# A change to a kernel

A Trainium2 kernel in raw Bass. Each change is traced through the code before it is run; then its result is given, and at the end why.

## The inputs

From the reference program:

~~~python
kernel_name = 'mk_perceiver_d1_seqx_r8_b6b185'
~~~

The reference program's inputs, by name, type and shape:

~~~text
x: float32 [16, 32, 512]
ctx_4096: float32 [16, 512, 512]
L0_xattn_W_lin1: float32 [64, 256]
L0_xattn_b_lin1: float32 [64]
L0_xattn_W_lin2: float32 [64, 256]
L0_xattn_b_lin2: float32 [64]
L0_xattn_W_conv1: float32 [32, 64]
L0_xattn_W_conv2: float32 [64, 64]
L0_xattn_W_conv3: float32 [32, 128]
L0_attn_norm_w: float32 [512]
L0_attn_in_proj_w: float32 [18560, 512]
L0_attn_conv_w: float32 [10240, 4]
L0_attn_conv_b: float32 [10240]
L0_attn_dt_bias: float32 [128]
L0_attn_A_log: float32 [128]
L0_attn_Dp: float32 [128]
L0_attn_gnorm_w: float32 [8192]
L0_attn_out_proj_w: float32 [512, 8192]
L0_ffn_w1q: float32 [1376, 128]
L0_ffn_a1: float32 [2, 512]
L0_ffn_b1: float32 [1376, 2]
L0_ffn_w3q: float32 [1376, 128]
L0_ffn_a3: float32 [2, 512]
L0_ffn_b3: float32 [1376, 2]
L0_ffn_w2q: float32 [512, 344]
L0_ffn_a2: float32 [2, 1376]
L0_ffn_b2: float32 [512, 2]
~~~

## The kernel

This version passes the check below. Parts that the changes do not touch are left out, as marked.

~~~python
from contextlib import ExitStack
import concourse.bass as bass
from concourse import mybir
F32 = mybir.dt.float32
F16 = mybir.dt.float16
BF16 = mybir.dt.bfloat16
I32 = mybir.dt.int32
ALU = mybir.AluOpType
ACT = mybir.ActivationFunctionType
X = mybir.AxisListType.X
B, S, D = 16, 32, 512
N = D
C = S
NT = N // 128
M = 4
K = 10
HALF = K // 2
BITS = 10
LEAD = HALF
PTS = 3
SUBS = 15
GROUPS = 12
GP = PTS * SUBS
PADN = GP * GROUPS
NSUB = (N - LEAD) // PTS + 2
GC = 32 * SUBS
RES = 3
RUNS = (0, 0, LEAD), (LEAD + 1, LEAD, N)
EXT = (LEAD + 1) * K + N + HALF - 1
# ... lines 30 to 33 left out
TOK = B * S
TT = TOK // 128
DT = D // 128
# ... lines 37 to 65 left out
def chain(eng, sem):
    count = [0]
    def link(ins):
        count[0] += 1
        ins.then_inc(sem, 1)
        eng.wait_ge(sem, count[0])
        return ins
    return link
def norm_and_keys(nc, io, scratch, mv_key, st_key, keys_in, weights, latn, fixed):
    with ExitStack() as ctx:
# ... lines 76 to 78 left out
        def sem(name):
            used.append(ctx.enter_context(nc.semaphore(name)))
            return used[-1]
# ... lines 82 to 94 left out
        P64 = B * N // 128
        A = sb("A", [128, 4, 3, P64], I32)
# ... lines 97 to 118 left out
        q_out = sem("q_out")
# ... lines 120 to 134 left out
        def load_keys(eng, m):
            for r in range(2):
                row = scratch["pk"][m, 2 * r:2 * r + 2, :].rearrange("(r h) (b n) -> r (h b) n", h=2, b=B)
                for tile, at in ((mv_key, 32 * m + r), (st_key, 32 * m + 2 + r)):
                    eng.dma_start(tile[at:at + 1, :, :, 0:N].rearrange("r h b n -> r (h b) n"), row).then_inc(keys_in, 16)
        @block.sync
        def _(sp):
# ... lines 142 to 149 left out
            sp.dma_start(scratch["q"], ci[:, :]).then_inc(q_out, 16)
            sp.wait_ge(q_out, 16)
# ... lines 152 to 199 left out
        def _(dve):
# ... lines 201 to 207 left out
            link(v.tensor_tensor(d, cmax, cmin, ALU.subtract))
# ... lines 209 to 211 left out
            for whole, high, low in ((d, dh, dl), (s, sh, sl)):
                link(v.tensor_scalar(high.bitcast(I32), whole.bitcast(I32), -4096, None, ALU.bitwise_and))
                link(v.tensor_tensor(low, whole, high, ALU.subtract))
            link(v.tensor_tensor(t0, sh, dh, ALU.mult))
            link(v.tensor_scalar(e, t0, -1.0, 1023.0, ALU.mult, ALU.add))
            for a, b in ((sh, dl), (sl, dh), (sl, dl)):
                link(v.tensor_tensor(t1, a, b, ALU.mult))
                link(v.tensor_tensor(e, e, t1, ALU.subtract))
            link(v.tensor_tensor(t1, e, r, ALU.mult))
            link(v.tensor_tensor(s, s, t1, ALU.add))
            link(v.tensor_scalar(cv[:, :], co[:, :], cmin, s, ALU.subtract, ALU.mult))
# ... lines 223 to 225 left out
            link(v.tensor_tensor(cf[:, :], cf[:, :], cg[:, :], ALU.subtract))
# ... lines 227 to 236 left out
            for t in range(4):
                last = v.tensor_scalar(latn[:, t, :], lat[:, t, :], mv[:, t, 0:1], rstd[:, t:t + 1],
                                       ALU.subtract, ALU.mult)
# ... lines 240 to 272 left out
            flat = A[:, :, :, :].rearrange("p m k i -> p (m k i)")
            flat2 = A2[:, :, :, :].rearrange("p m k i -> p (m k i)")
            for shift, mask in ((16, 0x030000FF), (8, 0x0300F00F), (4, 0x030C30C3), (2, 0x09249249)):
                link(v.scalar_tensor_tensor(flat2, flat, shift, flat, ALU.logical_shift_left, ALU.bitwise_or))
                link(v.tensor_scalar(flat, flat2, mask, None, ALU.bitwise_and))
# ... lines 278 to 289 left out
            for l, W in enumerate(weights):
# ... lines 291 to 299 left out
                link(v.tensor_tensor(copies[:, C:2 * C], both[:, l, :], coarse[:, l, :], ALU.subtract))
# ... lines 301 to 307 left out
def ranks(nc, io, scratch, rank, mv_key, st_key, keys_in):
    with ExitStack() as ctx:
# ... lines 310 to 312 left out
        def sem(name):
            used.append(ctx.enter_context(nc.semaphore(name)))
            return used[-1]
        sign = sb("sign", [128, 4, N], F16)
        less = sb("less", [128, 4, N], F16)
        tally = sb("tally", [128, 2, B, NT])
# ... lines 319 to 327 left out
        def _(pe):
# ... lines 329 to 331 left out
            for b in range(B):
# ... lines 333 to 345 left out
        def _(dve):
            v = nc.vector
            with dve.Fori(0, B) as b:
                for t in range(NT):
                    for m in (1, 3):
                        dve.wait_ge(compared, b * (M * NT) + (t * M + m + 1))
                        dve.wait_ge(counted, b * (2 * NT) + (2 * t + m // 2 + 1))
                        v.tensor_scalar(less[:, (2 * t + m // 2) % 4, :], diff[:, t % 2, m, :], 0.0, 0.0, ALU.is_lt,
                                        ALU.add, accum_out=rank[:, bass.ds(b + m * B, 1), t]).then_inc(counted, 1)
            dve.wait_ge(signed, B * 2 * NT + 4)
            v.tensor_scalar(rank[:, :, :].rearrange("p (a c) t -> p a c t", a=2)[:, :, 0:B, :], tally[:, :, :, :],
                            -0.5, (N - 1) / 2.0, ALU.mult, ALU.add).then_inc(scaled, 1)
        @block.scalar
        def _(act):
            with act.Fori(0, B) as b:
# ... lines 361 to 364 left out
                        nc.scalar.activation(sign[:, (2 * t + m // 2) % 4, :], diff[:, t % 2, m, :], ACT.Sign,
                                             accum_out=tally[:, m // 2, bass.ds(b, 1), t]).then_inc(signed, 1)
def inverse_root(v, link, out, var, root, tmp):
    link(v.reciprocal(out, root))
    link(v.tensor_tensor(tmp, out, out, ALU.mult))
    link(v.tensor_tensor(tmp, tmp, var, ALU.mult))
    link(v.tensor_scalar(tmp, tmp, -0.5, 1.5, ALU.mult, ALU.add))
    return link(v.tensor_tensor(out, out, tmp, ALU.mult))
def split16(v, link, high, low, whole):
    link(v.tensor_copy(high, whole))
    return link(v.tensor_tensor(low, whole, high, ALU.subtract))
def steps(eng, step, T, U):
    for s in list(range(U)):
        step(s % U, lambda lag, s=s: (s - lag, (s - lag) // U) if 0 <= s - lag < T else None)
    with eng.Fori(1, T // U) as i:
        for k in range(U):
            step(k, lambda lag, k=k: (i * U + (k - lag), i + (k - lag) // U))
    for s in range(T, T + U):
        step(s % U, lambda lag, s=s: (s - lag, (s - lag) // U) if 0 <= s - lag < T else None)
def gather_windows(nc, io, scratch, layer, O, feats, runs, perm, rank, fixed):
    with ExitStack() as ctx:
        def sb(name, shape, dt=F32):
            return ctx.enter_context(nc.sbuf_tensor(name + layer, shape, dt))
        used = []
        def sem(name):
            used.append(ctx.enter_context(nc.semaphore(name + "_gw" + layer)))
            return used[-1]
        H2 = EXT // 2
        ident, rep, place = (fixed[name] for name in ("ident", "rep", "place"))
        fb = sb("fb", [32, 2, N])
        t16 = sb("t16", [128, 2, NT * C], F16)
        l16 = sb("l16", [128, 2, NT * C], F16)
        onehot = sb("onehot", [128, 2, M * NT, EXT], F16)
        apart = sb("apart", [128, 3, EXT], F16)
        minus_rank = sb("minus_rank", [128, M * B, NT])
        unit = sb("unit_g", [128, 1])
        ext = sb("ext", [128, 4, EXT])
        cen = sb("cen", [128, 4, PADN])
        cen16 = sb("cen16", [128, 4, PADN], F16)
        QT = sb("QT", [128, 4, GROUPS, GC], F16)
        ptok = ctx.enter_context(nc.psum_tensor("ptok" + layer, [128, 2, 512], F32))
        pcen = ctx.enter_context(nc.psum_tensor("pcen" + layer, [128, 2, 512], F32))
        pext = ctx.enter_context(nc.psum_tensor("pext" + layer, [128, 2, 2, 512], F32))
        zeroed = sem("zeroed")
        f_in = [sem("f_in0"), sem("f_in1")]
        f_used = sem("f_used")
        tokens_out = sem("tokens_out")
        t16_ready = sem("t16_ready")
        l16_ready = sem("l16_ready")
        hot_ready = sem("hot_ready")
        rank_turned = sem("rank_turned")
        apart_ready = sem("apart_ready")
        late_hot = sem("late_hot")
        gathered = sem("gathered")
# ... lines 419 to 424 stand in the diff
        LATE = M * NT - HOT
        SL = 128 // O
        QO = 16 * (M + 2)
        ZEROS = 6
        ctx.callback(clear, nc, used)
        block = ctx.enter_context(nc.Block())
        def rows(tile, k, at, *dims):
            one = tile[:, k, at:at + 1]
# ... lines 433 to 438 stand in the diff
            c16 = scratch["c16"].rearrange("(m c) (s a x) -> m s c a x", m=2, s=SL, x=PADN)
            a = bass.ds(r * (4 // SL) + k // SL, 1)
            eng.dma_start(c16[m, k % SL][:, a, :].rearrange("c a x -> c (a x)"),
                          cen16[m * C:(m + 1) * C, k, :]).then_inc(q_out[k], 16)
        def store_windows(eng, k, r, m):
            q16 = scratch["q16"].rearrange("(c m) (e a g s x) -> m e s c a g x", m=M, e=SL // 2, g=GROUPS, s=2, x=GC)
            a = bass.ds(r * (4 // SL) + k // SL, 1)
            eng.dma_start(q16[m, k % SL // 2, k % 2][:, a, :, :].rearrange("c a g x -> c (a g) x"),
                          QT[m * C:(m + 1) * C, k, :, :]).then_inc(q_out[k], 16)
        @block.sync
        def _(sp):
            def step(k, at):
                if at(0):
                    b, i = at(0)
                    sp.wait_ge(f_used, b + 1)
                    for s0, n0, n1 in runs:
                        sp.dma_start(fb[:, k % 2, n0:n1], feats[k * C:(k + 1) * C, bass.ds(i, 1), s0:s0 + n1 - n0]
                                     .rearrange("c b n -> c (b n)")).then_inc(f_in[k % 2], 16)
                if at(2):
                    (b, r), k2 = at(2), (k - 2) % 4
                    sp.wait_ge(cen_ready, b + 3)
                    for m in range(2):
                        store_centre(sp, k2, r, m)
                if at(3):
                    (b, r), k3 = at(3), (k - 3) % 4
                    sp.wait_ge(q_v, b * QV + 5 * QV)
                    for m in range(M // 2 if late(b) else M):
                        store_windows(sp, k3, r, m)
            steps(sp, step, B, 4)
            for k in range(4):
                sp.wait_ge(q_out[k], QO * (B // 4) + QO)
        @block.gpsimd
        def _(pool):
            for tile in (cen, cen16):
                nc.gpsimd.memset(tile[:, :, LEAD:LEAD + 1], 0.0).then_inc(zeroed, 1)
                nc.gpsimd.memset(tile[:, :, N + 1:PADN], 0.0).then_inc(zeroed, 1)
            turns = QT[:, :, :, :].rearrange("p k g x -> p k (g x)").rearrange("p k (w x) -> p k w x", x=32 * RES)
            nc.gpsimd.memset(turns[:, :, :, PTS * K * RES:], 0.0).then_inc(zeroed, 1)
            nc.gpsimd.memset(turns[:, :, NSUB // RES:, 0:PTS * K * RES], 0.0).then_inc(zeroed, 1)
# ... lines 478 to 483 stand in the diff
            v.memset(unit[:, :], 1.0).then_inc(rank_turned, 1)
            v.tensor_scalar(minus_rank[:, :, :], rank[:, :, :], -1.0, None, ALU.mult).then_inc(rank_turned, 1)
            dve.sem_inc(l16_ready, 2)
            dve.sem_inc(q_v, 4 * QV)
            def step(k, at):
                if at(0):
                    (b, _), h = at(0), k % 2
                    dve.wait_ge(gathered, b + 1)
                    if not first(b):
                        dve.wait_ge(t16_ready, b + 1)
                        v.tensor_tensor(l16[:, h, :], ptok[:, h, 0:NT * C], t16[:, h, :],
                                        ALU.subtract).then_inc(l16_ready, 1)
                    for mt in range(HOT):
                        if first(b) and mt == HOT // 2:
                            dve.wait_ge(t16_ready, b + 1)
                            v.tensor_tensor(l16[:, h, :], ptok[:, h, 0:NT * C], t16[:, h, :],
                                            ALU.subtract).then_inc(l16_ready, 1)
                        v.tensor_scalar(onehot[:, h, mt, :], place[:, :],
                                        rank[:, bass.ds(b + perm[mt // NT] * B, 1), mt % NT], None,
                                        ALU.is_equal).then_inc(hot_ready, 1)
                if at(1):
                    (b, i), k = at(1), (k - 1) % 4
                    dve.wait_ge(zeroed, ZEROS)
                    dve.wait_ge(ext_ready, b + 3)
# ... lines 508 to 519 stand in the diff
                                    rows(cen, k, 0, (1, PTS), (0, K), (PTS, 2)), ALU.subtract).then_inc(q_v, 1)
            steps(dve, step, B, 4)
        @block.tensor
        def _(pe):
            pe.sem_inc(f_used, 2)
            pe.sem_inc(gathered, 2)
            def step(k, at):
                if at(0):
                    (b, i), h = at(0), k % 2
                    pe.wait_ge(f_in[h], (i * 32 + 16 * (k // 2 + 1)) * len(runs))
                    pe.wait_ge(l16_ready, b + 1)
                    pe.wait_ge(cen_ready, b + 1)
                    for t in range(NT):
                        last = nc.tensor.matmul(ptok[:, h, t * C:(t + 1) * C], fb[:, h, t * 128:(t + 1) * 128],
                                                ident[:, :], start=True, stop=True)
                    last.then_inc(tokens_out, 1)
                    nc.tensor.matmul(pcen[:, h, 0:N], rep[:, :], fb[:, h, :], start=True, stop=True).then_inc(f_used, 1)
                if at(1):
                    (b, _), k = at(1), (k - 1) % 4
                    h = k % 2
                    pe.wait_ge(l16_ready, b + 3)
                    pe.wait_ge(hot_ready, b * HOT + HOT)
                    pe.wait_ge(late_hot, b * LATE + LATE)
                    pe.wait_ge(ext_ready, b + 1)
                    for e in range(2):
                        for n in range(2 * NT):
                            half, t = (t16, l16)[n // NT], n % NT
                            for m in range(M):
                                last = nc.tensor.matmul(pext[m * C:(m + 1) * C, h, e, 0:H2],
                                                        half[:, h, t * C:(t + 1) * C],
                                                        onehot[:, h, m * NT + t, e * H2:(e + 1) * H2],
                                                        start=n == 0, stop=n == 2 * NT - 1)
                    last.then_inc(gathered, 1)
            steps(pe, step, B, 4)
        @block.scalar
        def _(act):
            act.sem_inc(cen_ready, 2)
            act.sem_inc(ext_ready, 2)
            act.wait_ge(zeroed, ZEROS)
            act.wait_ge(rank_turned, 2)
            def distance(b, j):
                mt = HOT + j
                nc.scalar.activation(apart[:, j % 3, :], place[:, :], ACT.Abs,
                                     bias=minus_rank[:, bass.ds(b + perm[mt // NT] * B, 1), mt % NT])\
                    .then_inc(apart_ready, 1)
            def hots(b, h, j0, j1):
                if j0 == 0:
                    distance(b, 0)
                for j in range(j0, j1):
                    if j + 1 < LATE:
                        act.wait_ge(late_hot, b * LATE + max(j - 1, 0))
                        distance(b, j + 1)
                    act.wait_ge(apart_ready, b * LATE + (j + 1))
                    nc.scalar.activation(onehot[:, h, HOT + j, :], apart[:, j % 3, :], ACT.Relu, scale=-1.0,
                                         bias=unit[:, :]).then_inc(late_hot, 1)
            def step(k, at):
                if at(0):
# ... lines 577 to 582 left out
                    nc.scalar.activation(t16[:, h, :], ptok[:, h, 0:NT * C], ACT.Copy).then_inc(t16_ready, 1)
# ... lines 584 to 586 left out
                if at(1):
                    (b, _), k1 = at(1), (k - 1) % 4
                    act.wait_ge(gathered, b + 3)
                    act.wait_ge(q_v, b * QV + QV)
                    nc.scalar.activation(ext[:, k1, :].rearrange("p (e x) -> p e x", e=2), pext[:, k1 % 2, :, 0:H2],
                                         ACT.Copy).then_inc(ext_ready, 1)
                if at(0):
# ... lines 594 to 596 left out
                    act.wait_ge(q_out[k], i * QO + QO)
                    act.wait_ge(q_v, b * QV + QV)
                    for s0, n0, n1 in RUNS:
                        nc.scalar.activation(cen16[:, k, s0:s0 + n1 - n0], pcen[:, h, n0:n1], ACT.Copy)
                        last = nc.scalar.activation(cen[:, k, s0:s0 + n1 - n0], pcen[:, h, n0:n1], ACT.Copy)
                    last.then_inc(cen_ready, 1)
                if at(3) and late(at(3)[0]):
                    (b, r), k3 = at(3), (k - 3) % 4
                    act.wait_ge(q_v, b * QV + 5 * QV)
                    for m in range(M // 2, M):
                        store_windows(act, k3, r, m)
            steps(act, step, B, 4)
def window_attention(nc, io, scratch, layer, O, W, hmax, stat):
    T = B * GROUPS
# ... lines 611 to 616 left out
    BW = 32 * SEG
    PB = 512 // BW
    NBK = -(-SUBS // PB)
    with ExitStack() as ctx:
# ... lines 621 to 625 left out
        def sem(name):
            used.append(ctx.enter_context(nc.semaphore(name + "_wa" + layer)))
            return used[-1]
        maskL = sb("maskL", [128, 128], F16)
        maskR = sb("maskR", [128, GC], F16)
        QX = sb("QX", [128, NQ, SUBS // RES, 4, 32 * RES], F16)
# ... lines 632 to 639 left out
        A = sb("Ap", [128, ND, GC])
        AT = sb("AT", [128, NA, GC])
        Vs = sb("Vs", [128, RV, SUBS * O])
        Hs = sb("Hs", [128, 2, SUBS * PTS * K])
        junk = sb("junk", [128, 2, SUBS * PTS * K])
# ... lines 645 to 672 left out
        def blocks(p, at, width):
            flat = pQ[:, p, :, 0:PB * BW].rearrange("p c (s x) -> p c s x", x=BW)[:, :, :, at:at + width]
            if PB * BW < 512 or SUBS % PB == 0:
                return flat
# ... lines 677 to 681 left out
        def wide(k, c):
            return QM[:, k, c, :].rearrange("p (w x r) -> p w x r", x=32, r=RES)
        def column(c):
            return W["neigh_hi"][:, 32 * c - 32:32 * c].unsqueeze(1).unsqueeze(3).to_broadcast([128, SUBS // RES, 32, RES])
        def valid(tile):
            return tile.rearrange("p (s x) -> p s x", x=32)[:, :, 0:PTS * K]
        @block.sync
        def _(sp):
            q16 = scratch["q16"].rearrange("p (e q s x) -> p e q s x", e=SL // 2, s=2, x=GC)
            c16 = scratch["c16"].rearrange("p (s q x) -> p s q x", s=SL, x=GP)
            def step(k, at):
                if at(0) and k % 2 == 0:
# ... lines 694 to 699 left out
                    for h in range(4):
                        sp.dma_start(QX[32 * h:32 * h + 32, kq:kq + 2, :, h, :].rearrange("p g w x -> p (g w) x"),
                                     src[32 * h:32 * h + 32, :, :].rearrange("p g (w x) -> p (g w) x", w=SUBS // RES))\
                            .then_inc(q_in[kq // 2], 16)
                if at(4) and k % 2 == 0:
                    (t, r), k = at(4), (k - 4) % U
                    if isinstance(t, int) and t == 0:
# ... lines 707 to 713 left out
        def _(pe):
# ... lines 715 to 717 left out
            def scores(k, at):
                if at(0):
                    t, r = at(0)
                    p, kq = k % 2, k % NQ
                    if isinstance(t, int) and t < NQ:
                        pe.wait_ge(wide_ready if t < NQ // 2 else wide_late, (t % (NQ // 2) + 1) * (SEG - 1))
                    qx = [QX[:, kq, u // RES, :, :].rearrange("p h (x r) -> p (h x) r", r=RES)[:, :, u % RES] for u in range(SUBS)]
                    qm = [QM[:, kq, :, :].rearrange("p c (w x r) -> p c w x r", x=32, r=RES)[:, :, u // RES, :, u % RES]
# ... lines 726 to 741 left out
            def mix(k, at):
                if at(5) and (k - 5) % SL == SL - 1:
# ... lines 744 to 750 left out
                    for slot, half in strips:
                        at0 = slot * O + 32 * half
                        out = pH[at0:at0 + 32, p, 0:GC].rearrange("p (s x) -> p s x", x=32)[:, :, 0:PTS * K]\
                            .rearrange("p s (n j) -> p s n j", n=PTS)
                        ctr = CT[:, first + slot, :].rearrange("p (s n) -> p s n", n=PTS).unsqueeze(3)\
                            .to_broadcast([128, SUBS, PTS, K])
# ... lines 757 to 759 left out
                    for u in range(SUBS):
                        for slot, half in strips:
                            at0 = slot * O + 32 * half
                            last = nc.tensor.matmul(pH[at0:at0 + 32, p, 32 * u:32 * u + PTS * K],
                                                    Vs[:, first + slot, u * O + 32 * half:u * O + 32 * half + 32],
                                                    AT[:, (first + slot) % NA, 32 * u:32 * u + PTS * K],
# ... lines 766 to 772 left out
        def _(dve):
# ... lines 774 to 783 left out
            def step(k, at):
# ... lines 785 to 802 left out
                if at(6) and (k - 6) % SL == SL - 1:
# ... lines 804 to 807 left out
                    v.tensor_reduce(hmax[:, bass.ds(q * GP, GP)],
                                    Hs[:, p, :].rearrange("p (n j) -> p n j", j=K), X, ALU.max).then_inc(hmax_done, 1)
            steps(dve, step, T, U)
        @block.gpsimd
        def _(pool):
# ... lines 813 to 820 left out
            def step(k, at):
                if at(1):
# ... lines 823 to 825 left out
                    nc.gpsimd.tensor_tensor(valid(Dm[:, p, :]), valid(Sc[:, p, :]),
                                            mx[:, p, :].unsqueeze(2).to_broadcast([128, SUBS, PTS * K]),
                                            ALU.subtract).then_inc(shifted, 1)
                if at(3):
# ... lines 830 to 832 left out
                    nc.gpsimd.tensor_tensor(valid(A[:, p, :]), valid(E[:, p, :]),
                                            R[:, p, :].unsqueeze(2).to_broadcast([128, SUBS, PTS * K]),
# ... lines 835 to 837 left out
        def _(act):
            act.dma_start(maskL[:, :], io["maskL"]).then_inc(const_in, 16)
            act.dma_start(maskR[:, :], io["maskR"]).then_inc(const_in, 16)
            for k in range(NQ // 2, NQ):
                for c in range(1, SEG):
                    nc.scalar.activation(wide(k, c), column(c), ACT.Copy).then_inc(wide_late, 1)
# ... lines 844 to 848 left out
            def step(k, at):
                if at(1):
# ... lines 851 to 853 left out
                    nc.scalar.activation(like(Sc[:, (k - 1) % ND, :], 32, PTS * K), blocks(p, 0, PTS * K), ACT.Copy)\
                        .then_inc(scores_out, 1)
                if at(1):
# ... lines 857 to 859 left out
                    nc.scalar.activation(like(Vs[:, kv % RV, :], O, O), blocks(p, 32, O), ACT.Copy).then_inc(vs_ready, 1)
                if at(6) and (k - 6) % SL == SL - 1:
                    (t, r), k6 = at(6), (k - 6) % U
                    q, p = pack(r, k6), k6 // SL % 2
                    rows = pH[:, p, 0:GC].rearrange("p (s x) -> p s x", x=32)[:, :, 0:PTS * K]
                    act.wait_ge(mixed, q + 1 + RV // SL)
                    act.wait_ge(hmax_done, q + 1)
                    nc.scalar.activation(Hs[:, p, :].rearrange("p (s x) -> p s x", x=PTS * K), rows, ACT.Copy,
# ... lines 868 to 881 left out
def instance_scales(v, link, dve, A, W, stat, part, mean, var, root, scale, shift, tmp, var_ready, root_ready):
    amax, bias = W["amax"][:, :], W["bias"][:, :]
    link(v.tensor_reduce(part[:, :, :], stat[:, :, :].rearrange("p a (b g) -> p a b g", g=GROUPS), X, ALU.add))
    link(v.tensor_scalar(part[:, :, :], part[:, :, :], 1.0 / (N * K), None, ALU.mult))
    link(v.tensor_tensor(tmp[:, :], part[:, 0, :], part[:, 0, :], ALU.mult))
    link(v.tensor_tensor(var[:, :], part[:, 1, :], tmp[:, :], ALU.subtract))
# ... lines 888 to 895 left out
def instance_norm(nc, io, scratch, layer, O, W, hmax, stat, w, latn):
    A = B * O // 128
    with ExitStack() as ctx:
# ... lines 899 to 901 left out
        def sem(name):
            used.append(ctx.enter_context(nc.semaphore(name + "_in" + layer)))
            return used[-1]
# ... lines 905 to 937 left out
        def _(act):
# ... lines 939 to 945 left out
            for q in range(TT):
                act.wait_ge(joined, q + 1)
                nc.scalar.activation(latn[:, q, :], ph[:, q, :], ACT.Copy).then_inc(kept, 1)
# ... lines 949 to 965 left out
def join_features(nc, io, w, kept, f2, W, stat, x1, row):
    A = B * 2 * C // 128
# ... lines 968 to 972 left out
        def sem(name):
            used.append(ctx.enter_context(nc.semaphore(name)))
            return used[-1]
# ... lines 976 to 1090 left out
def cross_attention(nc, io, scratch, x1, row):
    with ExitStack() as ctx:
        def sb(name, shape, dt=F32):
            return ctx.enter_context(nc.sbuf_tensor(name, shape, dt))
        rank = sb("rank", [128, M * B, NT])
# ... lines 1096 to 1105 left out
        with ExitStack() as kctx:
            mv_key, st_key = (kctx.enter_context(nc.sbuf_tensor(n, [128, 2, B, N + 2], F16)) for n in ("mv_key", "st_key"))
# ... lines 1108 to 1119 left out
def row_norm(nc, v, link, act_sqrt, src, dst, st, mv, tmp):
# ... lines 1121 to 1126 left out
    for t in range(TT):
        link(v.tensor_scalar(dst[:, t, :], src[:, t, :], mv[:, t, 0:1], rstd[:, t:t + 1],
                             ALU.subtract, ALU.mult))
def mamba_prepare(nc, io, scratch, P):
    NB = 2 * GR
    LATE = TAPS - 1
    with ExitStack() as ctx:
# ... lines 1134 to 1136 left out
        def sem(name):
            used.append(ctx.enter_context(nc.semaphore(name)))
            return used[-1]
# ... lines 1140 to 1142 left out
        x1 = P["acc"]
        xin = sb("xin", [128, TT, D])
        hn = sb("hn", [128, TT, D])
        row = P["row"]
        nw = sb("nw", [128, DT])
        wdt = sb("wdt", [128, DT, 128])
# ... lines 1149 to 1154 left out
        W = sb("W_s", [128, 4, DT, 128])
        W16 = sb("W16_s", [128, 4, 2, DT, 128], F16)
        taps = sb("taps_s", [128, NB * 5])
        cv = sb("cv_s", [128, 2, B, S])
# ... lines 1159 to 1167 left out
        hT_ready = sem("hT_ready")
        h_high = sem("h_high")
# ... lines 1170 to 1175 left out
        one_ready = sem("one_ready")
        ln_ready = sem("ln_ready")
        dta_ready = sem("dta_ready")
        dta_turned = sem("dta_turned")
        parts_ready = sem("parts_ready")
        seg_ready = sem("seg_ready")
        decay_ready = sem("decay_ready")
        w_high = sem("w_high_s")
        w_split = sem("w_split_s")
        projected = sem("projected_s")
        tapped = sem("tapped_s")
        conved = sem("conved_s")
        silued = sem("silued_s")
        cb_ready = sem("cb_ready")
        cb_masked = sem("cb_masked")
        v_chain = sem("v_chain_p")
        ctx.callback(clear, nc, used)
        block = ctx.enter_context(nc.Block())
        def channel(t):
            return t // 2 + GR * (t % 2)
        @block.sync
        def _(sp):
            def weights(t):
                sp.dma_start(W[:, t % 4, :, :], io["in_proj"][2 * CT_ + channel(t)]).then_inc(t_in[t % 4], 16)
            sp.dma_start(ident[:, :], io["ident"]).then_inc(i_in, 16)
            for dst, src in ((nw[:, :], io["norm_w"]), (P["conv"][:, :], io["conv"]),
                             (wdt[:, :, :], io["in_proj"][2 * CT_ + 2 * GR]), (hp[:, :], io["head_par"])):
                sp.dma_start(dst, src).then_inc(w_in, 16)
            for t in range(4):
                weights(t)
            sp.dma_start(causal[:, :], io["causal"]).then_inc(l_in, 16)
            sp.dma_start(later[:, :, :], io["later"].bitcast(BF16)).then_inc(l_in, 16)
            for t in range(4, NB):
                sp.wait_ge(w_split, t - 3)
                weights(t)
        @block.scalar
        def _(act):
            def high(t):
                act.wait_ge(t_in[t % 4], 16 * (t // 4 + 1))
                if t >= 4:
                    act.wait_ge(projected, t - 3)
                nc.scalar.activation(W16[:, t % 4, 0, :, :], W[:, t % 4, :, :], ACT.Copy, scale=2.0 ** 10)\
                    .then_inc(w_high, 1)
            def tap(t):
                act.wait_ge(projected, t + 1)
                if t >= 2:
                    act.wait_ge(silued, t - 1)
                c = channel(t) * 5
                nc.scalar.activation(cv[:, t % 2, :, :].rearrange("p b s -> p (b s)"), pr[:, t % 4, :], ACT.Identity,
                                     scale=taps[:, c + LATE:c + TAPS],
                                     bias=P["conv"][:, CT_ * 5 + c + TAPS:CT_ * 5 + c + TAPS + 1]).then_inc(tapped, 1)
            def silu(t):
                act.wait_ge(conved, LATE * (t + 1))
                if t >= 4:
# ... lines 1230 to 1242 stand in the diff
            nc.scalar.activation(sp_[:, 2, :], sp_[:, 1, :], ACT.Exp, scale=-1.0).then_inc(exp_ready, 1)
            act.wait_ge(taps_ready, 1)
            tap(0)
            act.wait_ge(one_ready, 1)
            nc.scalar.activation(sp_[:, 4, :], sp_[:, 3, :], ACT.Ln).then_inc(ln_ready, 1)
            high(4)
            for t in range(NB):
                if t + 1 < NB:
                    tap(t + 1)
                if t + 5 < NB:
                    high(t + 5)
                silu(t)
            for i in range(0, S, 2):
                act.wait_ge(seg_ready, i + 2)
                nc.scalar.activation(P["decay"][:, :, :, i:i + 2].rearrange("p q h i -> p i (q h)"),
                                     pr[:, i % 4:i % 4 + 2, :], ACT.Exp).then_inc(decay_ready, 2)
        @block.vector
        def _(dve):
            v = nc.vector
            link = chain(dve, v_chain)
            def low(t):
                dve.wait_ge(w_high, t + 1)
                v.scalar_tensor_tensor(W16[:, t % 4, 1, :, :], W[:, t % 4, :, :], 2.0 ** 10, W16[:, t % 4, 0, :, :],
                                       ALU.mult, ALU.subtract).then_inc(w_split, 1)
            def conv(t):
                dve.wait_ge(tapped, t + 1)
                raw = pr[:, t % 4, :].rearrange("p (b s) -> p b s", b=B)
                c = channel(t) * 5 + LATE
                for d in range(1, TAPS):
                    if d > 1:
                        dve.wait_ge(conved, t * LATE + d - 1)
                    late = cv[:, t % 2, :, d:]
                    v.scalar_tensor_tensor(late, raw[:, :, 0:S - d], taps[:, c - d:c - d + 1], late,
                                           ALU.mult, ALU.add).then_inc(conved, 1)
            def mask(g):
                dve.wait_ge(l_in, 32)
                dve.wait_ge(cb_ready, g + 1)
                v.tensor_tensor(P["cb"][:, g, :, :], pt[:, 2 + g % 2, :].rearrange("p (q i) -> p q i", q=TT),
                                causal[:, :].unsqueeze(1).to_broadcast([128, TT, 128]), ALU.mult)\
                    .then_inc(cb_masked, 1)
            for t in range(TT):
                last = v.tensor_scalar(hn[:, t, :], x1[:, t, :], row[:, 0, t:t + 1], row[:, 2, t:t + 1],
                                       ALU.subtract, ALU.mult)
            last.then_inc(hn_ready, 1)
            dve.wait_ge(w_in, 16 * 4)
            v.tensor_scalar(taps[:, :], P["conv"][:, CT_ * 5:], 2.0 ** -10, None, ALU.mult).then_inc(taps_ready, 1)
            for d in range(DT):
                dve.wait_ge(turned, d + 1)
                v.tensor_scalar(P["hT"][:, d, :], pt[:, d, :], nw[:, d:d + 1], None, ALU.mult).then_inc(hT_ready, 1)
            for d in range(DT):
                dve.wait_ge(h_high, d + 1)
                v.tensor_tensor(P["h16"][:, 1, d, :], P["hT"][:, d, :], P["h16"][:, 0, d, :],
                                ALU.subtract).then_inc(h_split, 1)
            low(0)
# ... lines 1297 to 1305 left out
            for t in range(TT):
                link(v.tensor_scalar(xin[:, t, :], x1[:, t, :], row[:, 0, t:t + 1], row[:, 1, t:t + 1],
                                     ALU.subtract, ALU.mult))
# ... lines 1309 to 1319 left out
            for t in range(2, NB):
# ... lines 1321 to 1331 left out
                if t == 9:
                    dve.wait_ge(dta_turned, 1)
                    link(v.tensor_copy(P["dt"][:, :, :].rearrange("p q h -> p (q h)"), pt[:, 0, :]))
                    link(v.tensor_copy(parts[:, 0, :], pt[:, 1, :]))
                    link(v.tensor_tensor(rest[:, 0, :], pt[:, 1, :], parts[:, 0, :], ALU.subtract))
                if t == 11:
                    link(v.tensor_copy(parts[:, 1, :], rest[:, 0, :]))
                    link(v.tensor_tensor(rest[:, 1, :], rest[:, 0, :], parts[:, 1, :], ALU.subtract))
# ... lines 1340 to 1346 left out
        def _(pe):
# ... lines 1348 to 1358 left out
            for d in range(DT):
# ... lines 1360 to 1364 left out
            for d in range(DT):
                pe.wait_ge(hT_ready, d + 1)
                last = nc.tensor.matmul(pr[:, 3, :], wdt[:, d, :], P["hT"][:, d, :], start=d == 0, stop=d == DT - 1)
            last.then_inc(dt_raw, 1)
            for t in range(NB):
                if t == 0:
                    pe.wait_ge(h_split, DT)
# ... lines 1372 to 1376 left out
                for d in range(DT):
                    for a, b in ((0, 0), (0, 1), (1, 0)):
                        last = nc.tensor.matmul(pr[:, t % 4, :], W16[:, t % 4, a, d, :], P["h16"][:, b, d, :],
                                                start=d + a + b == 0, stop=d == DT - 1 and a == 1)
# ... lines 1381 to 1402 left out
def mamba_mix(nc, io, scratch, P):
    T, U = CT_, TPG
    LATE = TAPS - 1
    with ExitStack() as ctx:
# ... lines 1407 to 1411 left out
        def sem(name):
            used.append(ctx.enter_context(nc.semaphore(name)))
            return used[-1]
# ... lines 1415 to 1418 left out
        Wg = sb("Wg", [128, 2, DT, 128])
        Wh = sb("Wh", [128, 2, DT, 128])
        W16 = sb("W16", [128, 2, 4, 2, DT, 128], F16)
        h16 = P["h16"]
        Wo = sb("Wo", [128, 2, D])
        taps = sb("taps_m", [128, CT_ * 5])
        cv = sb("cv_m", [128, 2, B, S])
# ... lines 1426 to 1481 left out
        def _(sp):
            def step(k, at):
                if at(0):
                    t, r = at(0)
                    if isinstance(t, int) and t == 1:
# ... lines 1487 to 1500 left out
        def _(pe):
# ... lines 1502 to 1505 left out
            def project(out, i, quarter):
                for d in range(DT):
                    for a, b in ((0, 0), (0, 1), (1, 0)):
                        last = nc.tensor.matmul(out, W16[:, i, quarter, a, d, :], h16[:, b, d, :],
                                                start=d + a + b == 0, stop=d == DT - 1 and a == 1)
                return last
            def step(k, at):
# ... lines 1513 to 1536 left out
                if at(1):
                    (t, r), k1 = at(1), (k - 1) % U
                    if isinstance(t, int) and t == 0:
# ... lines 1540 to 1542 left out
                    if k1 == 2 and not (isinstance(r, int) and r == 0):
# ... lines 1544 to 1566 left out
        def _(act):
# ... lines 1568 to 1571 left out
            def step(k, at):
                if at(0):
                    t, r = at(0)
                    if isinstance(t, int) and t == 0:
# ... lines 1576 to 1579 left out
                if at(3):
# ... lines 1581 to 1583 left out
                    nc.scalar.activation(Wo16[:, k3 % 2, 0, :], Wo[:, k3 % 2, :], ACT.Copy,
                                         scale=2.0 ** 10).then_inc(wo_high, 1)
                    act.wait_ge(yg_ready, t + 5)
                    nc.scalar.activation(yw[:, k3 % 2, 0, :], yg[:, k3 % 2, :], ACT.Copy,
# ... lines 1588 to 1594 left out
                if at(0):
# ... lines 1596 to 1598 left out
                    nc.scalar.activation(cv[:, k % 2, :, :].rearrange("p b s -> p (b s)"), pX[:, :], ACT.Identity,
                                         scale=taps[:, bass.ds(t * 5 + TAPS - 1, 1)],
                                         bias=P["conv"][:, bass.ds(t * 5 + TAPS, 1)]).then_inc(tapped, 1)
# ... lines 1602 to 1605 left out
            def split_step(k, at):
                if at(0):
                    t, r = at(0)
                    for i, raw, raw_in, used_mm in ((0, Wg, g_in, gate_mm), (1, Wh, h_in, hid_mm)):
                        act.wait_ge(raw_in[k % 2], loads(k, r))
                        act.wait_ge(used_mm, t + 1)
                        nc.scalar.activation(W16[:, i, k % 4, 0, :, :], raw[:, k % 2, :, :], ACT.Copy,
# ... lines 1613 to 1616 left out
        def _(dve):
            v = nc.vector
            v.tensor_scalar(taps[:, :], P["conv"][:, 0:CT_ * 5], 2.0 ** -10, None, ALU.mult).then_inc(zeroed, 1)
# ... lines 1620 to 1630 left out
            def step(k, at):
# ... lines 1632 to 1642 left out
                if at(4) and (k - 4) % U == U - 1:
# ... lines 1644 to 1663 left out
                    for q in range(TT):
                        v.scalar_tensor_tensor(P["acc"][:, q, :], pO[:, q, :], rms[:, 2, q:q + 1], P["acc"][:, q, :],
                                               ALU.mult, ALU.add).then_inc(folded, 1)
                if at(1):
# ... lines 1668 to 1670 left out
                    v.tensor_tensor(hc[:, k1 % 2, :, :, :],
                                    pT[:, :].rearrange("p (q h x) -> p q h x", q=TT, h=2),
                                    P["dt"][:, :, bass.ds(t * 2, 2)].unsqueeze(3).to_broadcast([128, TT, 2, HD]),
                                    ALU.mult).then_inc(hc_ready, 1)
                if at(3):
                    (t, r), k3 = at(3), (k - 3) % U
                    dve.wait_ge(yw_high, t + 3)
                    v.scalar_tensor_tensor(yw[:, k3 % 2, 1, :], yg[:, k3 % 2, :], chan[:, 1, bass.ds(t, 1)],
                                           yw[:, k3 % 2, 0, :], ALU.mult, ALU.subtract).then_inc(yw_ready, 1)
                    dve.wait_ge(wo_high, t + 1)
                    v.scalar_tensor_tensor(Wo16[:, k3 % 2, 1, :], Wo[:, k3 % 2, :], 2.0 ** 10,
                                           Wo16[:, k3 % 2, 0, :], ALU.mult, ALU.subtract).then_inc(wo_split, 1)
                if at(0):
                    t, r = at(0)
                    dve.wait_ge(tapped, t + 1)
                    raw = pX[:, :].rearrange("p (b s) -> p b s", b=B)
# ... lines 1687 to 1692 left out
            def split_step(k, at):
                if at(1):
                    (t, _), k1 = at(1), (k - 1) % U
                    if isinstance(t, int) and t == 1:
# ... lines 1697 to 1699 left out
                    for i, raw in ((0, Wg), (1, Wh)):
                        dve.wait_ge(w_high, t * 2 + i + 1)
                        v.scalar_tensor_tensor(W16[:, i, k1 % 4, 1, :, :], raw[:, k1 % 2, :, :], 2.0 ** 10,
                                               W16[:, i, k1 % 4, 0, :, :], ALU.mult, ALU.subtract).then_inc(w_split, 1)
# ... lines 1704 to 1706 left out
        def _(pool):
# ... lines 1708 to 1710 left out
            def step(k, at):
                if at(1):
                    (t, r), k1 = at(1), (k - 1) % U
                    pool.wait_ge(mixed, t + 1)
                    for h in range(2):
                        nc.gpsimd.tensor_tensor(
                            MT[:, k1 % 2, h, :, :].rearrange("p q (b i) -> p q b i", b=4),
                            P["cb"][:, bass.ds(r, 1), :, :].rearrange("p g q (b i) -> p (g q) b i", b=4),
                            P["decay"][:, :, bass.ds(t * 2 + h, 1), :].to_broadcast([128, TT, 4, S]),
                            ALU.mult).then_inc(mt_ready, 1)
                if at(3):
                    (t, r), k3 = at(3), (k - 3) % U
                    pool.wait_ge(sq_ready, t + 3)
                    if k3 == 0:
                        if not (isinstance(r, int) and r == 0):
# ... lines 1726 to 1733 left out
def feed_forward(nc, io, scratch, P, out):
    with ExitStack() as ctx:
# ... lines 1736 to 1738 left out
        def sem(name):
            used.append(ctx.enter_context(nc.semaphore(name)))
            return used[-1]
        HT = 4 * FR
        LR = 38
# ... lines 1744 to 1749 left out
        a13 = sb("a13", [128, DT, LR])
# ... lines 1751 to 1753 left out
        rows = sb("rows_f", [LR, 4])
# ... lines 1755 to 1757 left out
        x2 = P["acc"]
# ... lines 1759 to 1762 left out
        xT = sb("xT_f", [128, DT, TOK])
# ... lines 1764 to 1821 left out
        def _(sp):
# ... lines 1823 to 1826 left out
            sp.dma_start(rows[:, :], io["rows"]).then_inc(b_in, 16)
# ... lines 1828 to 1837 left out
        def _(act):
# ... lines 1839 to 1841 left out
            nc.scalar.activation(W16[:, 0, 0, :], w13[:, 0, :], ACT.Copy, scale=UP).then_inc(w_high, 1)
            nc.scalar.activation(W16[:, 1, 0, :], w13[:, 1, :], ACT.Copy, scale=UP).then_inc(w_high, 1)
            act.wait_ge(b_in, 32)
            nc.scalar.activation(bh[:, :], b13[:, :], ACT.Copy, scale=UP).then_inc(b_high, 1)
            act.wait_ge(xf_ready, 1)
            nc.scalar.activation(X16[:, 0, :], xf[:, :], ACT.Copy).then_inc(x_high, 1)
            act.wait_ge(w2_in, 48)
            nc.scalar.activation(A2[:, :, 0:2], a2[:, :, :], ACT.Copy, scale=UP).then_inc(w2_high, 1)
            nc.scalar.activation(W2[:, 0, :, :], w2[:, :, :], ACT.Copy, scale=UP).then_inc(w2_high, 1)
            for n in range(HT):
# ... lines 1852 to 1858 left out
                nc.scalar.activation(u16[:, n % 2, 0, :], u_of(n), ACT.Copy).then_inc(u_high, 1)
                if n % 4 == 3 and n >= 4:
                    act.wait_ge(uf_ready, 3 * (n // 4))
                    nc.scalar.activation(uf16[:, 0, n // 4 - 1, :], uf[:, n // 4 - 1, :], ACT.Copy).then_inc(uf_high, 1)
            act.wait_ge(uf_ready, 3 * FR)
            nc.scalar.activation(uf16[:, 0, FR - 1, :], uf[:, FR - 1, :], ACT.Copy).then_inc(uf_high, 1)
        @block.vector
        def _(dve):
# ... lines 1867 to 1873 left out
            for d in range(DT):
                dve.wait_ge(turned, d + 1)
                v.tensor_copy(xT[:, d, :], turned_to(d)).then_inc(xT_ready, 1)
                if d:
                    dve.wait_ge(xT_ready, d + 1)
                    last = v.tensor_tensor(xf[:, :], xT[:, 0, :] if d == 1 else xf[:, :], xT[:, d, :], ALU.add)
                    if d < DT - 1:
                        link(last)
            last.then_inc(xf_ready, 1)
            def low(i):
                dve.wait_ge(w_high, i + 1)
                v.scalar_tensor_tensor(W16[:, i, 1, :], w13[:, i, :], UP, W16[:, i, 0, :],
                                       ALU.mult, ALU.subtract).then_inc(w_split, 1)
            low(0)
            dve.wait_ge(x_high, 1)
            v.tensor_tensor(X16[:, 1, :], xf[:, :], X16[:, 0, :], ALU.subtract).then_inc(x_split, 1)
# ... lines 1890 to 1893 left out
            link(v.tensor_scalar(lh[:, 1, :], L16[:, :], rows[:, 1:2], None, ALU.mult))
            v.scalar_tensor_tensor(L16[:, :], lh[:, 0, :], rows[:, 0:1], lh[:, 1, :], ALU.mult, ALU.add)\
                .then_inc(la_ready, 1)
            dve.wait_ge(b_high, 1)
            link(v.tensor_scalar(bh[:, :], bh[:, :], rows[:, 3:4], None, ALU.mult))
            v.scalar_tensor_tensor(B16[:, :], b13[:, :], rows[:, 2:3], bh[:, :], ALU.mult, ALU.add).then_inc(b_split, 1)
            dve.wait_ge(w2_high, 2)
            v.scalar_tensor_tensor(A2[:, :, 2:4], a2[:, :, :], UP, A2[:, :, 0:2], ALU.mult, ALU.subtract)\
                .then_inc(a2_split, 1)
            for n in range(HT):
# ... lines 1904 to 1913 left out
                v.tensor_tensor(u16[:, n % 2, 1, :], u_of(n), u16[:, n % 2, 0, :], ALU.subtract).then_inc(u_split, 1)
                if n == 5:
                    v.scalar_tensor_tensor(W2[:, 1, :, :], w2[:, :, :], UP, W2[:, 0, :, :], ALU.mult, ALU.subtract)\
                        .then_inc(w2_split, 1)
                if n % 4 == 3 and n >= 4:
                    r = n // 4 - 1
                    dve.wait_ge(uf_high, r + 1)
                    v.tensor_tensor(uf16[:, 1, r, :], uf[:, r, :], uf16[:, 0, r, :], ALU.subtract).then_inc(uf_split, 1)
            dve.wait_ge(uf_high, FR)
            v.tensor_tensor(uf16[:, 1, FR - 1, :], uf[:, FR - 1, :], uf16[:, 0, FR - 1, :], ALU.subtract)\
# ... lines 1924 to 1943 left out
        def _(pe):
            pe.wait_ge(i_in, 16)
            pe.wait_ge(xn_ready, 1)
            for d in range(DT):
# ... lines 1948 to 1952 left out
            pe.wait_ge(xT_ready, DT)
            for d in range(DT):
                last = nc.tensor.matmul(pl[0:LR, :], a13[:, d, :], xT[:, d, :], start=d == 0, stop=d == DT - 1)
# ... lines 1956 to 2001 left out
def program(nc, io, scratch, out):
    with ExitStack() as ctx:
        def sb(name, shape):
            return ctx.enter_context(nc.sbuf_tensor(name, shape, F32))
        P = {"acc": sb("acc", [128, TT, D]), "row": sb("row", [128, 3, TT])}
        cross_attention(nc, io, scratch, P["acc"], P["row"])
        with ExitStack() as mctx:
            def msb(name, shape, dt=F32):
                return mctx.enter_context(nc.sbuf_tensor(name, shape, dt))
            P["hT"] = msb("hT", [128, DT, TOK])
            P["h16"] = msb("h16", [128, 2, DT, TOK], F16)
            P["dt"] = msb("dt_tok", [128, TT, HEADS])
            P["decay"] = msb("decay", [128, TT, HEADS, S])
            P["cb"] = msb("cb", [128, GR, TT, 128])
            P["conv"] = msb("conv", [128, (CT_ + 2 * GR) * 5])
            mamba_prepare(nc, io, scratch, P)
            mamba_mix(nc, io, scratch, P)
        feed_forward(nc, io, scratch, P, out)
def constants():
    import numpy as np
    c = {}
    c["idx"] = ((np.arange(B * N) % N).reshape(128, -1) / 512.0).astype(np.float16)
    unit = np.repeat(np.array([32.0, 2.0 ** -10], np.float16), B)[None, None, :, None]
# ... lines 2025 to 2028 left out
    lead = np.where(e < LEAD * K, np.minimum(e % K, e // K + LEAD), -1)
    place = np.where(e < (LEAD + 1) * K, lead, np.minimum(e - (LEAD + 1) * K, N - 1))
# ... lines 2031 to 2040 left out
    c["rows"] = np.stack([mid, 1 - 2.0 * mid, 1024.0 * low, 1 - 2.0 * low], 1).astype(np.float32)
    c["maskL"] = np.array([[1024.0 * (i % 32 // K == n) * (n < PTS) for i in range(128)] for n in range(128)], np.float16)
    c["maskR"] = np.tile(np.array([-1024.0 * (x // K != n) * (n < PTS) for n in range(128)], np.float16), (1, SUBS))
    return c
def kernel(**inputs):
# ... lines 2046 to 2050 left out
    arrays = {
        "x": a["x"].reshape(B * S, D),
        "coords": a["ctx_4096"][:, :3, :].transpose(1, 0, 2).reshape(3 * B, N),
# ... lines 2054 to 2068 left out
    arrays["in_proj"] = w.reshape(-1, 128, DT, 128).transpose(0, 3, 2, 1)
    arrays["out_proj"] = a["L0_attn_out_proj_w"].T.reshape(CT_, 128, D)
    arrays["norm_w"] = a["L0_attn_norm_w"].reshape(DT, 128).T
# ... lines 2072 to 2084 left out
    arrays["a13"] = np.concatenate([a["L0_ffn_a1"]] * 3 + [gap] + [a["L0_ffn_a3"]] * 3)\
        .reshape(38, DT, 128).transpose(2, 1, 0)
# ... lines 2087 to 2094 left out
    out = nc.dram_tensor("out_0_dram", (B, S, D), F32, kind="ExternalOutput").ap()
    def dram(name, shape, dt=F32):
        return nc.dram_tensor("scratch_" + name, shape, dt).ap()
    scratch = {"q": dram("q", (48, N), I32), "f0": dram("f0", (B * C, N)),
               "pk": dram("pk", (M, 4, B * N), F16)}
    scratch.update({"q16": dram("q16", (128, B * GROUPS * GC), F16),
                    "c16": dram("c16", (2 * C, B * PADN), F16),
                    "f1": dram("f1", (128, B // 4, PADN))})
# ... lines 2103 to 2105 left out
~~~

## The check

Each version is built for the chip and then run in the instruction-level simulator with its race detector on. The run must end, and the outputs must be finite and agree with the reference within bounds. A version can fail by a data race, a semaphore race, a deadlock, NaN or inf, wrong values, a read of memory that it has not written, or a refusal by the build. The simulator fills memory that was never written with NaN and refuses most reads of bytes that still belong to an earlier tile.

## Change 1, to the kernel above

~~~diff
--- before.py
+++ after.py
@@ -419,6 +419,7 @@
         ext_ready = sem("ext_ready")
         cen_ready = sem("cen_ready")
         q_v = sem("q_v")
+        q_pool = sem("q_pool")
         q_out = [sem(f"q_out{k}") for k in range(4)]
         QV = PTS + 1
         HOT = 10
@@ -433,6 +434,15 @@
             return bass.AP(one.tensor, one.offset, [one.ap[0]] + [list(d) for d in dims])
         def first(b):
             return isinstance(b, int) and b == 0
+        def final(b):
+            return isinstance(b, int) and b == B - 1
+        def differ(eng, k, n):
+            flat = QT[:, k, :, :].rearrange("p g x -> p (g x)").rearrange("p (w x r) -> p w x r", x=32, r=RES)
+            W3 = NSUB // RES
+            return eng.tensor_tensor(flat[:, 0:W3, n * K:(n + 1) * K, :],
+                              rows(ext, k, LEAD * K + HALF - 1 + n, (PTS * RES, W3), (1, K), (PTS, RES)),
+                              rows(cen, k, n, (PTS * RES, W3), (0, K), (PTS, RES)),
+                              ALU.subtract)
         def late(b):
             return isinstance(b, int) and b >= B - 2
         def store_centre(eng, k, r, m):
@@ -478,6 +488,10 @@
             pool.wait_ge(zeroed, ZEROS)
             for k in range(4):
                 pool.sem_inc(q_out[k], QO)
+            pool.wait_ge(ext_ready, B + 2)
+            pool.wait_ge(cen_ready, B + 2)
+            pool.wait_ge(q_out[(B - 1) % 4], (B // 4) * QO)
+            differ(nc.gpsimd, (B - 1) % 4, PTS - 1).then_inc(q_pool, 1)
         @block.vector
         def _(dve):
             v = nc.vector
@@ -508,12 +522,11 @@
                     dve.wait_ge(cen_ready, b + 3)
                     dve.wait_ge(q_out[k], i * QO + QO)
                     flat = QT[:, k, :, :].rearrange("p g x -> p (g x)").rearrange("p (w x r) -> p w x r", x=32, r=RES)
-                    W3 = NSUB // RES
-                    for n in range(PTS):
-                        v.tensor_tensor(flat[:, 0:W3, n * K:(n + 1) * K, :],
-                                        rows(ext, k, LEAD * K + HALF - 1 + n, (PTS * RES, W3), (1, K), (PTS, RES)),
-                                        rows(cen, k, n, (PTS * RES, W3), (0, K), (PTS, RES)),
-                                        ALU.subtract).then_inc(q_v, 1)
+                    for n in range(PTS - 1 if final(b) else PTS):
+                        differ(v, k, n).then_inc(q_v, 1)
+                    if final(b):
+                        dve.wait_ge(q_pool, 1)
+                        dve.sem_inc(q_v, 1)
                     dve.wait_ge(q_v, b * QV + 5 * QV - 1)
                     v.tensor_tensor(flat[:, 0, 0:PTS * K, 0:2].rearrange("p (n j) r -> p n j r", n=PTS),
                                     rows(ext, k, 0, (K, PTS), (1, K), (K * PTS, 2)),
@@ -1230,13 +1243,13 @@
                     act.wait_ge(cb_ready, t // 2 - 1)
                 nc.scalar.activation(BC[:, t % 4, :], cv[:, t % 2, :, :].rearrange("p b s -> p (b s)"), ACT.Silu)\
                     .then_inc(silued, 1)
+            for d in range(DT):
+                act.wait_ge(hT_ready, d + 1)
+                nc.scalar.activation(P["h16"][:, 0, d, :], P["hT"][:, d, :], ACT.Copy).then_inc(h_high, 1)
             high(0)
             high(1)
             act.wait_ge(w_in, 16 * 4)
             nc.scalar.activation(aneg[:, :], hp[:, 1:2], ACT.Exp)
-            for d in range(DT):
-                act.wait_ge(hT_ready, d + 1)
-                nc.scalar.activation(P["h16"][:, 0, d, :], P["hT"][:, d, :], ACT.Copy).then_inc(h_high, 1)
             high(2)
             high(3)
             act.wait_ge(z_ready, 1)
~~~

### Trace

1. Hunks in order.
   - Names: a semaphore `q_pool`, made by `sem(...)`, so it is in `used`.
   - Helpers: `final(b)` and `differ(eng, k, n)`. `differ` reads `ext` and `cen` and writes `QT[:, k]`.
   - GpSimd: after its `q_out` increments, three waits, then one `differ` on slot `(B - 1) % 4`, with n = 2, raising `q_pool`.
   - VectorE: the loop over n runs through `differ`. In the final step it stops at n = 1, waits on `q_pool`, and raises `q_v` by a plain `sem_inc`.
   - `mamba_prepare`, ScalarE: the `h16` high halves move ahead of `high(0)`, `high(1)` and the `aneg` Exp.

2. Does `final(b)` ever hold? `steps` with T = 16 and U = 4 runs s = 0..3 in Python, then `Fori(1, 4)` for s = 4..15, then s = 16..19 in Python. The VectorE window step is `at(1)`. At s = 16 it gives b = 15 and i = 3 as ints, with k = (0 - 1) % 4 = 3. Inside the loop b is an expression, so `isinstance(b, int)` is false. At s = 1..3, b is 0..2. The branch is taken exactly once, on slot 3, which is the slot GpSimd names.

3. GpSimd waits.
   - `ext_ready` starts at 2 by `act.sem_inc` and gains one per step, so 18 means b = 15's `ext` is written. VectorE waits for the same number, `b + 3` = 18.
   - `cen_ready` is likewise 18. Its increment is on the last of four in-order ScalarE copies.
   - `(B // 4) * QO` is 4*QO. VectorE's `i * QO + QO` with i = 3 is also 4*QO.
   - One round of slot 3 adds two centre stores and four window stores, 6*16 = 96 = QO. The first QO comes from GpSimd itself.
   - Can b = 15's centre stores help fill 4*QO while b = 11's windows are still being read? They follow `cen_ready` 18, and ScalarE reaches that only after its own `act.wait_ge(q_out[k], i * QO + QO)`, also 4*QO. So b = 11's reads of QT slot 3 are complete.

4. Memory written by GpSimd. NSUB = 507 // 3 + 2 = 171, so W3 = 57. With n = 2 the write covers x = 20..29 and r = 0..2, which are elements 60..89 of each 96. VectorE's n = 0 and n = 1 cover 0..59. GpSimd's zero fills cover 90 and up, and windows from 57 on, and its `wait_ge(zeroed, ZEROS)` separates them anyway. All three writes are disjoint.
   The repair write `flat[:, 0, 0:PTS * K, 0:2]` does overlap the GpSimd write in window 0. It comes after `dve.wait_ge(q_pool, 1)` on the same engine, so it is ordered behind GpSimd's completion. Nothing rewrites `ext[:, 3]` or `cen[:, 3]` after b = 15.

5. Operand legality on GpSimd. `ext`, `cen` and `QT` are all SBUF tensors, so the ban on GpSimd touching PSUM does not apply. The patterns are 128 partitions by [57, 10, 3], with a zero step in `cen`. The largest `ext` index is 5*10 + 5 - 1 + 2 + 9*56 + 9 + 6 = 575, and EXT = 60 + 512 + 4 = 576, so it is inside. The arithmetic is an fp32 subtraction stored as fp16, as on VectorE.

6. Stores of b = 15. They wait for `b * QV + 5 * QV` = 80. Before the step `q_v` totals 16 + 60 = 76. VectorE's two subtractions and the `sem_inc` give 79, the repair waits for `b*QV + 5*QV - 1` = 79, and its increment gives 80. Reaching 79 needs all three increments, so the repair cannot overtake n = 0 or n = 1, and 80 includes `q_pool`. The counts hold.

7. Can the plain `sem_inc` satisfy an earlier wait in place of another increment? The Trainium skill's PSUM page warns that a sequencer-only increment may fire while earlier engine instructions are still running. Here b = 14's repair raises 75 to 76, and b = 14's window stores wait for 76. After it come n = 0, n = 1, the `q_pool` wait and the `sem_inc`. GpSimd's conditions (`ext_ready`, `cen_ready` and `q_out[3]` at 4*QO) do not name b = 14's repair: ScalarE's `q_v` wait for b = 15 is only 64. So no semaphore edge alone puts that repair ahead of the increment.
   VectorE executes its queue in order, and two subtractions of 1710 elements stand between. GpSimd also needs a whole 1710-element subtraction after the same `ext_ready`. By time, 76 comes from the repair. What remains open is whether the race detector treats a VectorE `sem_inc` as later than the earlier VectorE completions. The printed lines do not settle that, so it stays as a risk for outcome C.

8. Cycle test. GpSimd's late waits depend on ScalarE's b = 15 copies and b = 11's stores. ScalarE's copies need `gathered` 18 and `q_v` 64. None of these needs VectorE's final step, so `q_pool` always arrives. GpSimd has no printed work behind this instruction in the block that another engine waits for.

9. Mamba hunk, progress. ScalarE now blocks first on `hT_ready`. VectorE reaches those lines after `hn_ready`, `w_in` and `turned`. Its own `low(0)`, the first wait on `w_high`, follows the `h_split` loop. PE's printed projection waits `h_split` before t = 0. Lines 1348 to 1358 and 1360 to 1364 are left out, but no printed producer of `hT` needs `w_high`. Sync's reload waits on `w_split`, from t = 4 on, and the first four weight loads need nothing. No cycle shows.

10. `aneg` carries no increment. Formerly `h_high` came after it, and now it does not. Which later signals cover it? `high(2)`, `high(3)`, `exp_ready` and `ln_ready` all follow the Exp on ScalarE's in-order queue. The reader of `aneg` is in lines left out. Its natural use, multiplying the softplus result, must come after the `Ln` and so after `ln_ready`. The `w_in` wait stays ahead of the Exp that reads `hp`.

11. Weighing. No access is found unordered, no count is off and no wait is unsatisfiable. The riskiest new access is GpSimd's write into `QT[:, 3]`, closed against the repair and the stores by `dve.wait_ge(q_pool, 1)`, and against old reads by the 4*QO wait. The one residual doubt is the sequencer increment of `q_v` in step 7, possible only under a strict detector. The forecast is a pass, with C as the main alternative.

Verdict before the run: it passes the check (chance of passing: 66 in 100).

### Result

The version failed with a semaphore race.

~~~text
SemaphoreRace: DVE (I-2434) increments semaphore 137:q_v_gw1 from 78 to 79 and is not ordered after SP (I-1931)'s wait for it >= 76, which can be met by DVE (I-2424) (incremented it to 76) and also by this update: on hardware the wait may pass after either.
~~~

## Trying a fix

Step 7 found it: the final step's `dve.sem_inc(q_v, 1)` is the update from 78 to 79, and SP waits for 76. A repair must order it behind the counted increments; a VectorE wait for `q_v` at 78 directly before it does so for every waiter, ScalarE's late stores included.

~~~diff
--- before.py
+++ after.py
@@ -527,4 +527,5 @@
                     if final(b):
                         dve.wait_ge(q_pool, 1)
+                        dve.wait_ge(q_v, b * QV + 5 * QV - 2)
                         dve.sem_inc(q_v, 1)
                     dve.wait_ge(q_v, b * QV + 5 * QV - 1)
~~~

At b = 15 the new wait asks for 78, which the n = 1 subtraction supplies; it completes behind b = 14's repair, so the plain increment follows all that 76 counts. The total stays 80 and no new cycle arises, since both subtractions are already issued. The remaining risk is a second fault hidden so far, above all the reader of `aneg` in left-out lines, which likely waits on `ln_ready`. That risk is modest. Chance of passing: 85 in 100.

The patched version passed the check.

The run confirms that the wait for 78 removes the race, and no second fault showed; the patched version was not run on a chip. This cures the fault. The "must" before the patch is too strict: ordering the increment after the waits for 76 themselves would also do. With the added wait VectorE must see its two subtractions complete before `dve.sem_inc(q_v, 1)`, and the next line waited for them anyway. GpSimd keeps its share. The moved `h16` copies ran only with the rest, and the forecast's `ln_ready` reader of `aneg` was a guess at left-out lines.

## Why change 1 failed

The rule that decides the case is the one step 7 takes from the PSUM page: the sequencer waits for earlier instructions to be dispatched, not completed. An increment that an earlier wait did not count, and that is large enough to meet it in place of a counted one, is safe only when it is ordered after that wait, or after the increments that the wait counted.

Before the change the third increment hung on n = 2's `tensor_tensor`, so it fired at that instruction's completion, on a FIFO engine, behind the `b = 14` repair.

By that rule a chip could store slot 2's windows before the repair lands. This was not run on a chip.

The trace in hindsight. Step 7 asked the right question, cited the right rule and found that "no semaphore edge alone puts that repair ahead of the increment". It then closed by time: "By time, 76 comes from the repair", and held that "The printed lines do not settle that".

The lines do not show how the detector works, but the rule that step 7 cites settles what a chip may do. The argument "VectorE executes its queue in order" covers the two subtractions, not `dve.sem_inc(q_v, 1)`, which is not in the engine's queue. The check asks for order, and a duration is no order. The only wait between the subtractions and the increment was `dve.wait_ge(q_pool, 1)`, and the three GpSimd conditions that step 7 lists do not include the repair.

Step 11's "No access is found unordered" contradicts step 7: the stores of slot 2's windows are not ordered after the `b = 14` repair that writes them. Its "possible only under a strict detector" is false too: by the rule that step 7 cites the increment can land early on the chip. Step 6's sums are right but count totals only; they do not ask which increment meets the earlier wait for 76. The index and store counts in steps 2 to 5 recount correctly.

To carry over. When an increment attached to an engine instruction is replaced by a plain `sem_inc` on the same semaphore, check, for each earlier wait that does not count it, that it is ordered after that wait or after the increments that the wait counted. Otherwise it may meet an earlier wait in their place, and relative durations do not close that.
